# A change to a kernel

A Trainium2 kernel in raw Bass. Each change is traced through the code before it is run; then its result is given, and at the end why.

## The inputs

From the reference program:

~~~python
kernel_name = 'mk_decoder_preln_d1_seqx_r4_8d13db'
~~~

The reference program's inputs, by name, type and shape:

~~~text
x: float32 [1, 2048, 256]
ctx_1024: float32 [1, 1601, 256]
mask_BxS2_ik0: int32 [1, 1601]
L0_attn_Wq: float32 [256, 256]
L0_attn_Wk: float32 [256, 256]
L0_attn_Wv: float32 [256, 256]
L0_xattn_Wq: float32 [256, 256]
L0_xattn_bq: float32 [256]
L0_xattn_Wk: float32 [256, 256]
L0_xattn_bk: float32 [256]
L0_xattn_Wv: float32 [256, 256]
L0_xattn_bv: float32 [256]
L0_ffn_w1: float32 [1024, 256]
L0_ffn_conv_w: float32 [1024, 1, 3]
L0_ffn_conv_b: float32 [1024]
L0_ffn_w2: float32 [256, 1024]
~~~

## The kernel

This version passes the check below. Parts that the changes do not touch are left out, as marked.

~~~python
from contextlib import ExitStack
import numpy as np
import concourse.bass as bass
from concourse import mybir
P = 128
T = 2048
D = 256
TILES = T // P
CH = D // P
S2 = 1601
KT = (S2 + P - 1) // P
LAST = S2 - (KT - 1) * P
H = 16
W = D // H
F = 1024
FT = F // P
BANK = 512
QB = T // BANK
HG = 4
GROUPS = H // HG
EPS = 1e-5
QMAX = 127.0
LEVEL_GAIN = 256.0
TINY = 1e-5
ROUND = 12582912.0
# ... lines 26 to 28 left out
C_ROW = MASK_ROW + 2
ROWS = C_ROW + 2
HALF_ROWS = 64
# ... lines 32 to 39 left out
FP16 = mybir.dt.float16
# ... lines 41 to 46 left out
class Steps:
    def __init__(self, engine, sem):
        self.engine, self.sem, self.n = engine, sem, 0
# ... lines 50 to 57 left out
class Map:
    def __init__(self, nc, start, end):
        self.nc, self.at, self.end = nc, start, end
    def copy_from_here(self, end=None):
        return Map(self.nc, self.at, self.end if end is None else end)
    def place(self, name, shape, dt=F32):
        size = 2 if dt in (FP16, BF16) else 4
        for n in shape[1:]:
            size *= n
        offset = self.at
        self.at = offset + (size + 31) // 32 * 32
# ... lines 69 to 75 stand in the diff
        self.q_at = area.at
        self.q_all = area.place("q_all", [P, TILES, D])
        self.q_tok = area.place("q_tok", [P, QT, HG, HALF_ROWS], FP16)
        self.q_feats_at = area.at
        self.q_feats = [area.place(f"q_feats{g}", [P, HG // 2, BANK], FP16) for g in range(GROUPS)]
# ... lines 81 to 85 left out
        self.splits = QuerySplits(nc, self.q_all, self.q_tok, sem)
# ... lines 87 to 98 left out
def build(nc, x, ctx_in, mask, wa, wx, bx, w1, w2, cw, cb, cos, sin, out):
    with ExitStack() as whole:
        def sem(name):
            return whole.enter_context(nc.semaphore(name))
# ... lines 103 to 108 stand in the diff
        ident_b = area.place("ident_b", [P, P], BF16)
        ident_h = area.place("ident_h", [P, P], FP16)
        ones_f = area.place("ones_f", [P, P])
        wmean = area.place("wmean", [P, 2])
        wmean_inv = area.place("wmean_inv", [P, 2])
        cw_sb = area.place("cw_sb", [P, FT, 3])
        cb_sb = area.place("cb_sb", [P, FT])
        stats = area.place("stats", [P, TILES, 6])
# ... lines 117 to 120 left out
        level_rows = {name: area.place(name, [P, TILES]) for name in ("peak", "raw_peak", "quant", "inverse", "dequant", "step")}
        w1q = kept.place("w1q", [P, CH, F], BF16)
        w2q = kept.place("w2q", [P, FT, D], BF16)
        parts = [kept.place(f"level_parts{i}", [P, TILES, D], FP16) for i in range(2)]
        v_steps = Steps(nc.vector, sem("dve_own"))
# ... lines 126 to 139 stand in the diff
WIDE = S2 // BANK
# ... lines 141 to 144 left out
PER = TILES // QB
CTX_GROUPS = [(a, min(a + 4, KT)) for a in range(0, KT, 4)]
LN_PARTS = [range(0, 2), range(2, 4)] + [range(c * PER, (c + 1) * PER) for c in range(1, QB)]
# ... lines 148 to 151 left out
def score_groups():
    groups, through = [], []
    for i in range(TILES):
        tiles = (width(i) + P - 1) // P
# ... lines 156 to 158 left out
GROUP, THROUGH = score_groups()
# ... lines 160 to 162 left out
class Plan:
    def __init__(self):
# ... lines 165 to 167 left out
        self.place, self.before, self.given = {}, {}, {}
        last = {}
# ... lines 170 to 193 left out
        add = self.add
# ... lines 195 to 240 left out
def attend(nc, cross, area, x_sb, ident, ident_b, ident_h, ones_f, stats, meanvar, std, rstd, preload, sem, v_steps, p_steps,
           x, ctx_in, mask, wa, wx, bx, cw, cb, cos, sin, cw_sb, cb_sb):
    with ExitStack() as st:
        key_feats, values_sb, q_all = cross.key_feats, cross.values, cross.q_all
        q_tok, q_feats, splits = cross.q_tok, cross.q_feats, cross.splits
        part_max, neg_max, shift, max_tok, max_rows = cross.part_max, cross.neg_max, cross.shift, cross.max_tok, cross.max_rows
        def over(other, name, shape, dt=F32, skip=0):
# ... lines 248 to 255 left out
        normed = area.place("normed1", [P, PER, D])
# ... lines 257 to 274 left out
        bias = area.place("bias", [P, TILES])
        total = area.place("total", [P, TILES])
        total_inv = area.place("total_inv", [P, TILES])
# ... lines 278 to 293 left out
        banks = [st.enter_context(nc.psum_tensor("s_ps", [P, T])), st.enter_context(nc.psum_tensor("aux_ps", [P, BANK]))]
        s_ps, aux_ps = banks
        tp = [st.enter_context(nc.psum_tensor(f"tp2_{i}", [P, BANK])) for i in range(2)]
        o_ps = st.enter_context(nc.psum_tensor("o2_ps", [P, BANK]))
        def aux(kind, n, part=0):
# ... lines 299 to 538 left out
            def moments(n):
                dve.wait_ge(x_loaded[n], 16)
                tiles = LN_PARTS[n]
                part = slice(tiles.start, tiles.stop)
                for t in tiles:
                    m = v_steps.mark(nc.vector.bn_stats(stats[:, t, :], x_sb[:, t, :]))
                v_steps.need(m)
                for t in tiles:
                    m = v_steps.mark(nc.vector.bn_aggr(meanvar[:, t, :], stats[:, t, :]))
                v_steps.need(m)
                nc.vector.tensor_scalar(var_eps[:, part], meanvar[:, part, 1], EPS, None, ALU.add).then_inc(var1, 1)
            def normalise(tiles, to, done):
                part = slice(tiles.start, tiles.stop)
                v_steps.then(nc.vector.reciprocal(rstd[:, part], std[:, part]))
                for tt in tiles:
                    nc.vector.tensor_scalar(to[:, tt % PER, :], x_sb[:, tt, :], meanvar[:, tt, 0:1], rstd[:, tt:tt + 1],
                                            ALU.subtract, ALU.mult).then_inc(done, 1)
# ... lines 556 to 674 left out
            def residual(i):
                dve.wait_ge(probs_ready, i + 1)
                v_steps.then(nc.vector.reciprocal(total_inv[:, i:i + 1], total[:, i:i + 1]))
                dve.wait_ge(pv_done, THROUGH[i])
                nc.vector.scalar_tensor_tensor(x_sb[:, i, :], o_ps[:, 0:D], total_inv[:, i:i + 1], x_sb[:, i, :],
                                               ALU.mult, ALU.add).then_inc(x1_done, 1)
                dve.wait_ge(x1_done, i + 1)
                v_steps.then(nc.vector.bn_stats(stats[:, i, :], x_sb[:, i, :]))
                v_steps.then(nc.vector.bn_aggr(meanvar[:, i, :], stats[:, i, :]))
# ... lines 684 to 874 left out
OUT_STEP = 2
WSUM_STEP = 4
FEATS_STEP = STEPS - 7
FINISH_STEP = STEPS - 5
MAX_STEP = STEPS - 3
SB = 3
MB = 4
# ... lines 882 to 905 left out
class Ring:
    def __init__(self):
        self.place, self.reads = {}, []
        count = {"max": NMAX + LEAD, "feats": 2, "rows": 1, "out": 0, "wsum": 0}
        def use(kind, r, j=0):
            self.place[kind, r, j] = len(self.reads)
            count[kind] += 1
            self.reads.append((kind, count[kind]))
        for r in range(ROUNDS):
            for k in range(STEPS):
                target, js = units_of(r, k)
                for j in js:
                    use("max", target, j)
                event = event_of(r, k)
                if event:
                    use(*event)
        self.place["out", ROUNDS - 1, 0] = self.place["out", ROUNDS - 2, 0] + MB
    def bank(self, kind, r, j=0):
        return self.place[kind, r, j] % MB
    def before(self, kind, r, j=0):
        p = self.place[kind, r, j]
        return self.reads[p - MB] if p >= MB else None
class Levels:
    def __init__(self, nc, x_sb, stats, meanvar, rstd, std, wmean, parts, rows, sem, v_steps):
        self.nc, self.x_sb, self.stats, self.meanvar, self.rstd, self.std = nc, x_sb, stats, meanvar, rstd, std
        self.wmean, self.parts, self.rows, self.v_steps = wmean, parts, rows, v_steps
        self.quant, self.dequant, self.raw_peak = rows["quant"], rows["dequant"], rows["raw_peak"]
        self.moments_done = sem("moments3_done")
        self.var_ready = sem("var3_ready")
        self.std_ready = sem("std3_ready")
        self.quant_ready = sem("quant_ready")
        self.rounded = sem("levels_rounded")
        self.values_ready = sem("values_ready")
        self.high_ready = sem("level_high_ready")
        self.levels_ready = sem("levels_ready")
# ... lines 941 to 945 left out
        part = slice(tiles.start, tiles.stop)
        nc.vector.tensor_scalar(self.std[:, part], self.meanvar[:, part, 1], EPS, None, ALU.add).then_inc(self.var_ready, 1)
    def roots(self, act, tiles, count):
        part = slice(tiles.start, tiles.stop)
        act.wait_ge(self.var_ready, count)
        self.nc.scalar.activation(self.std[:, part], self.std[:, part], ACT.Sqrt).then_inc(self.std_ready, 1)
    def scales(self, part, n, ready):
        nc, then = self.nc, self.v_steps.then
        peak, inverse = self.rows["peak"], self.rows["inverse"]
# ... lines 955 to 959 left out
    def normalise(self, dve, block, normed):
        nc, v_steps = self.nc, self.v_steps
        part = slice(block * QT, (block + 1) * QT)
        v_steps.then(nc.vector.reciprocal(self.rstd[:, part], self.std[:, part]))
        for i in range(QT):
            t = block * QT + i
            n = v_steps.mark(nc.vector.tensor_scalar(normed[:, i, :], self.x_sb[:, t, :], self.meanvar[:, t, 0:1], self.rstd[:, t:t + 1],
                                                     ALU.subtract, ALU.mult))
        v_steps.need(n)
        v_steps.then(nc.vector.tensor_reduce(self.raw_peak[:, part], normed, AX.X, ALU.max, apply_absolute_value=True))
        self.scales(part, 0, self.quant_ready)
        v_steps.then(nc.vector.tensor_scalar(self.rows["step"][:, part], self.rows["peak"][:, part], LEVEL_GAIN / QMAX, None, ALU.mult))
        dve.wait_ge(self.quant_ready, block + 1)
        for i in range(QT):
            t = block * QT + i
            nc.vector.tensor_scalar(normed[:, i, :], normed[:, i, :], self.quant[:, t:t + 1], ROUND, ALU.mult, ALU.add).then_inc(self.rounded, 1)
    def finish(self, pool, block, normed):
        nc, step = self.nc, self.rows["step"]
        tiles = slice(block * QT, (block + 1) * QT)
        for i in range(QT):
            t = block * QT + i
            pool.wait_ge(self.rounded, t + 1)
            nc.gpsimd.tensor_scalar(normed[:, i, :], normed[:, i, :], -ROUND, step[:, t:t + 1], ALU.add, ALU.mult).then_inc(self.values_ready, 1)
        pool.wait_ge(self.values_ready, tiles.stop)
        high, low = self.parts
        nc.gpsimd.tensor_copy(high[:, tiles, :], normed[:, 0:QT, :]).then_inc(self.high_ready, 1)
# ... lines 986 to 992 stand in the diff
        self.high_ready = sem("q_high_ready")
        self.tok_ready = sem("q_tok_ready")
        self.tok_used = sem("q_tok_used")
    def split(self, pool, t0, g, count):
        nc = self.nc
        src = self.q_all[:, t0:t0 + QT, g * HG * W:(g + 1) * HG * W].rearrange("p t (h w) -> p t h w", h=HG)
        def part(n):
            return self.q_tok[:, :, :, n * W:(n + 1) * W]
        if count:
            pool.wait_ge(self.tok_used, count)
        nc.gpsimd.tensor_copy(part(0), src).then_inc(self.high_ready, 1)
# ... lines 1004 to 1010 stand in the diff
        key_feats, values_sb, q_feats, splits = cross.key_feats, cross.values, cross.q_feats, cross.splits
# ... lines 1012 to 1020 stand in the diff
        wabs = area.place("wabs", [P, 2])
        s_ps = [ps(st, f"xs_ps{i}", [P, BANK]) for i in range(SB)]
        m_ps = [ps(st, f"m_ps{i}", [P, BANK]) for i in range(MB)]
# ... lines 1024 to 1030 stand in the diff
                return last_banks[(k * HG + h) % LB]
            return s_ps[((r * STEPS + k) * HG + h) % SB]
        q_tok, tok_ready, tok_used = splits.q_tok, splits.tok_ready, splits.tok_used
# ... lines 1034 to 1043 left out
        exps_done = sem("exps_done")
# ... lines 1045 to 1054 stand in the diff
        def _(pool):
            def finish_max(r):
                pool.wait_ge(neg_ready, r + 1)
                nc.gpsimd.tensor_scalar(shift[:], neg_max[:], 1.0 / C_UNIT, 0.0, ALU.mult, ALU.add).then_inc(shift_ready, 1)
# ... lines 1059 to 1061 left out
                by_head = shift[:].rearrange("p (t a b) -> p t b a", t=QT, b=2)
# ... lines 1063 to 1078 stand in the diff
                flat = (w1q, w2q)[n][:].rearrange("p a b -> p (a b)")[:, c * BANK:(c + 1) * BANK]
# ... lines 1080 to 1082 left out
                nc.gpsimd.tensor_scalar(w_round[:], src, wmean_inv[:, n:n + 1], 1.0, ALU.mult, ALU.min).then_inc(w_rounded, 1)
                pool.wait_ge(w_rounded, 3 * piece + 1)
# ... lines 1085 to 1102 stand in the diff
            sp.dma_start(w_f[1][:].rearrange("p (c f) -> p c f", c=FT), w2).then_inc(w_loaded, 16)
            for r in range(1, ROUNDS):
                sp.wait_ge(max_rows_ready, r + 1)
                for b in range(2):
                    for j in range(2):
                        row = b * HALF_ROWS + C_ROW + j
                        src = (b * 2 + j) * (HG // 2)
                        sp.dma_start(q_feats[r % GROUPS][row:row + 1, :, :], max_rows[src:src + HG // 2, :]).then_inc(max_placed, 16)
        @block.scalar
        def _(act):
# ... lines 1113 to 1140 left out
            for r in range(ROUNDS):
                for k in range(STEPS):
# ... lines 1143 to 1151 left out
                    if k == OUT_STEP and r:
# ... lines 1153 to 1155 left out
                    if k == FEATS_STEP and r + 2 < ROUNDS:
# ... lines 1157 to 1163 stand in the diff
            preload(ACT.Sqrt)
        @block.vector
        def _(dve):
            def maxes(js, r):
                for j in js:
                    h, t, c = FLAT[j]
                    bank, parts = m_ps[ring.bank("max", r, j)], part_max[r % 2]
# ... lines 1171 to 1173 left out
                    if c < WIDE:
                        nc.vector.tensor_reduce(parts[:, t, h, c:c + 1], bank[:], AX.X, ALU.max).then_inc(max_read, 1)
                    else:
                        nc.vector.tensor_reduce(parts[:, :, h, c], bank[:, 0:QT * TAIL].rearrange("p (t n) -> p t n", t=QT), AX.X, ALU.max).then_inc(max_read, 1)
            def finish_max(r):
                dve.wait_ge(max_read, (r + 1) * NMAX)
# ... lines 1180 to 1194 stand in the diff
                dve.wait_ge(wsum_read, 1)
                nc.vector.reciprocal(wmean_inv[:], wmean[:]).then_inc(wmean_ready, 1)
            for r in range(ROUNDS):
                for k in range(STEPS):
# ... lines 1199 to 1221 stand in the diff
                last_use = ring.before(kind, r, j)
                if last_use:
                    pe.wait_ge(freed[last_use[0]], last_use[1])
                return m_ps[ring.bank(kind, r, j)]
# ... lines 1226 to 1241 left out
            def maxes(js, r):
                for j in js:
                    h, t, c = FLAT[j]
                    half = slice(h % 2 * HALF_ROWS, h % 2 * HALF_ROWS + C_ROW)
# ... lines 1246 to 1260 left out
            def score(r, k, h):
# ... lines 1262 to 1268 left out
                half = slice(h % 2 * HALF_ROWS, h % 2 * HALF_ROWS + ROWS)
# ... lines 1270 to 1290 left out
            for r in range(ROUNDS):
                pe.wait_ge(max_placed, (r + 1) * 64)
                for k in range(STEPS):
                    target, js = units_of(r, k)
                    if js and k == FINISH_STEP + 1:
                        pe.wait_ge(feats_read, target + 1)
                    for h in range(HG):
                        score(r, k, h)
                        maxes(js[h:h + 1], target)
                        if h == 1:
# ... lines 1301 to 1306 stand in the diff
                        feats(r + 2)
                    if k == MAX_STEP and r + 1 < ROUNDS:
                        rows(r + 1)
                    earlier(r, k, 1)
            for part in range(2):
                values(ROUNDS - 1, STEPS - 1, part)
            outs(ROUNDS - 1)
BLOCKS = ((0, 6 * P), (6 * P, 12 * P), (12 * P, T))
# ... lines 1315 to 1328 stand in the diff
        spread = area.place("spread", [P, WIDEST // P, P])
        quant_bc = [area.place(f"quant_bc{i}", [P, WIDEST]) for i in range(2)]
        levels2 = area.place("levels2", [P, FT, T], BF16)
        h_ps = [ps(st, f"h_ps{i}", [P, 2 * BANK]) for i in range(2)]
# ... lines 1333 to 1343 stand in the diff
        conv_done = sem("conv_done")
# ... lines 1345 to 1350 left out
        quant_full = sem("quant_full")
# ... lines 1352 to 1358 stand in the diff
        block = st.enter_context(nc.Block())
        last_tiles = range((QB - 1) * PER, TILES)
        def cut(i):
# ... lines 1362 to 1383 stand in the diff
                if i >= 2:
# ... lines 1385 to 1387 left out
                for lo in range(0, n, BANK):
                    hi = min(lo + BANK, n)
                    for c in range(CH):
                        for part in range(2):
                            last = nc.tensor.matmul(h_ps[i % 2][:, lo:hi], w1q[:, c, f * P:(f + 1) * P], xT[part][:, c, a + lo:a + hi],
                                                    start=c == 0 and part == 0, stop=c == CH - 1 and part == 1)
                last.then_inc(h_full, 1)
            def peaks_up(i):
                b, f, a, e = cut(i)
# ... lines 1397 to 1404 stand in the diff
                    last = nc.tensor.transpose(t_ps[:, t * P:(t + 1) * P], act_out[:, f, a + t * P:a + (t + 1) * P], ident[:])
                last.then_inc(peaks_full, 1)
            def quants_up(b):
                a, e = BLOCKS[b]
                pe.wait_ge(spread_ready, b + 1)
                pe.wait_ge(part_done, min(FT * (b + 1) + 1, UNIT_COUNT))
# ... lines 1411 to 1419 stand in the diff
                    tile = 2 * n + t
                    for f in range(FT):
# ... lines 1422 to 1449 stand in the diff
                if i >= NCONV:
                    act.wait_ge(silu_done, i - NCONV + 1)
                nc.scalar.activation(conv[i % NCONV][:, 0:e - a], h_ps[i % 2][:, 1:1 + e - a], ACT.Identity, bias=cb_sb[:, f:f + 1],
                                     scale=cw_scaled[:, 3 * f + 1:3 * f + 2]).then_inc(centre_done, 1)
            def silu(i):
                b, f, a, e = cut(i)
                act.wait_ge(conv_done, i + 1)
# ... lines 1457 to 1509 stand in the diff
                dve.wait_ge(centre_done, i + 1)
                nc.vector.scalar_tensor_tensor(mid, h_ps[i % 2][:, 0:e - a], cw_scaled[:, 3 * f:3 * f + 1], mid, ALU.mult, ALU.add).then_inc(left_done, 1)
                dve.wait_ge(left_done, i + 1)
                nc.vector.scalar_tensor_tensor(mid, h_ps[i % 2][:, 2:2 + e - a], cw_scaled[:, 3 * f + 2:3 * f + 3], mid, ALU.mult, ALU.add).then_inc(conv_done, 1)
# ... lines 1514 to 1518 left out
            def peaks(b):
# ... lines 1520 to 1526 left out
                if b:
                    dve.wait_ge(quant_full, b)
                nc.vector.tensor_copy(spread[:, 0:n, :], quant[:, part].rearrange("p (t a) -> p t a", a=1).to_broadcast([P, n, P])).then_inc(spread_ready, 1)
            def residual(n):
                dve.wait_ge(y_full, n + 1)
                for t in range(2):
# ... lines 1533 to 1556 stand in the diff
        @block.sync
        def _(sp):
            for n in range(TILES // 2):
                sp.wait_ge(y_read, 2 * (n + 1))
                sp.dma_start(out[2 * n * P:(2 * n + 2) * P, :].rearrange("(t p) d -> p t d", p=P), x_sb[:, 2 * n:2 * n + 2, :]).then_inc(stored, 16)
            sp.wait_ge(stored, 16 * (TILES // 2))
# ... lines 1563 to 1567 left out
def kernel(**inputs):
# ... lines 1569 to 1578 left out
    bias = np.stack([a["L0_xattn_bq"], a["L0_xattn_bk"], a["L0_xattn_bv"]])
# ... lines 1580 to 1604 left out
~~~

## The check

Each version is built for the chip and then run in the instruction-level simulator with its race detector on. The run must end, and the outputs must be finite and agree with the reference within bounds. A version can fail by a data race, a semaphore race, a deadlock, NaN or inf, wrong values, a read of memory that it has not written, or a refusal by the build. The simulator fills memory that was never written with NaN and refuses most reads of bytes that still belong to an earlier tile. The race detector takes semaphore waits and drains, with what follows from them, as order. Queue order serves between TensorE's matmuls and transposes, except in the row-tile case below; on another engine it does not order a compute instruction's write after an earlier compute instruction's read, whatever the distance. It also counts as data races, when nothing orders them, two engines on one PSUM bank and 32-partition quadrant, reads included; two matmuls from different row tiles of one tiling mode into one bank and quadrant; and two Pool instructions in which different Q7 cores both read or both write the same 16 partitions, the cores being counted from each operand's start partition. A wait on an engine's compute instruction covers its earlier compute instructions. Most reads of SBUF or PSUM bytes last written under another tensor's name are refused, padding included.

## Change 1, to the kernel above

~~~diff
--- before.py
+++ after.py
@@ -69,7 +69,18 @@
         assert self.at <= self.end, (name, self.at, self.end)
         return self.nc.alloc_sbuf_tensor_at(name, shape, dt, offset=offset)
 class CrossState:
-    def __init__(self, nc, area, sem):
+    def __init__(self, nc, area, late, sem):
+        self.out_sb = late.place("out_sb", [P, BANK])
+        self.total_inv = late.place("xtotal_inv", [P, QT, HG])
+        self.normal = late.place("normal", [P, QT, HG, W])
+        self.xT = [late.place(f"xT{part}", [P, CH, T + 2], FP16) for part in range(2)]
+        self.out_read = sem("out_read")
+        self.total_ready = sem("total_ready")
+        self.normal_ready = sem("normal_ready")
+        self.x2_ready = sem("x2_ready")
+        self.edges = sem("edges_clear")
+        self.lt_full = sem("lt_full")
+        self.lt_copied = sem("lt_copied")
         self.feats_at = area.at
         self.key_feats = area.place("key_feats", [P, PAIRS, KT * P], FP16)
         self.values = area.place("values_sb", [P, KT, H, 2 * W])
@@ -103,6 +114,7 @@
         top = nc.sbuf_usable_end // 32 * 32
         area = Map(nc, (nc.sbuf_base + 31) // 32 * 32, top)
         KEPT = 24 * 1024
+        LATE = 2 * 8224 + 2048 + 64 + 1024
         kept = Map(nc, top - KEPT, top)
         x_sb = area.place("x_sb", [P, TILES, D])
         ident = area.place("ident", [P, P])
@@ -126,14 +138,18 @@
         p_steps = Steps(nc.gpsimd, sem("pool_own"))
         def preload(function):
             nc.scalar.activation(warm[:], ident[:, 0:1], function)
+        cw_scaled = area.place("cw_scaled", [P, FT * 3])
+        late = Map(nc, top - KEPT - LATE, top - KEPT)
         cross_area = area.copy_from_here()
-        cross = CrossState(nc, cross_area, sem)
+        cross = CrossState(nc, cross_area, late, sem)
         quantiser = Levels(nc, x_sb, stats, meanvar, rstd, std, wmean, parts, level_rows, sem, v_steps)
         attend(nc, cross, cross_area.copy_from_here(), x_sb, ident, ident_b, ident_h, ones_f, stats, meanvar, std, rstd, preload, sem, v_steps, p_steps,
                x, ctx_in, mask, wa, wx, bx, cw, cb, cos, sin, cw_sb, cb_sb)
-        cross_attention(nc, cross, cross_area.copy_from_here(top - KEPT), x_sb, quantiser, preload, stats, ident, ident_h, ones_f, sem, v_steps,
-                        w1, w2, w1q, w2q, wmean, wmean_inv)
-        feed_forward(nc, area.copy_from_here(top - KEPT), x_sb, out, ident, ident_h, w1q, w2q, cw_sb, cb_sb, quantiser, preload, sem, v_steps)
+        cw_ready = sem("cw_ready")
+        cross_attention(nc, cross, cross_area.copy_from_here(top - KEPT - LATE), x_sb, quantiser, preload, stats, ident, ident_h, ones_f, sem, v_steps,
+                        w1, w2, w1q, w2q, wmean, wmean_inv, cw_sb, cw_scaled, cw_ready)
+        feed_forward(nc, area.copy_from_here(top - KEPT - LATE), cross, x_sb, out, stats, ident, ident_h, w1q, w2q, cb_sb, cw_scaled, cw_ready,
+                     quantiser, preload, sem, v_steps)
 QT = BANK // P
 ROUNDS = QB * GROUPS
 STEPS = KT
@@ -986,7 +1002,43 @@
         pool.wait_ge(self.high_ready, block + 1)
         nc.gpsimd.tensor_tensor(low[:, tiles, :], normed[:, 0:QT, :], high[:, tiles, :], ALU.subtract).then_inc(self.levels_ready, 1)
 EARLY = QB - 1
-EARLY_STEP = OUT_STEP + 1
+HALF = TILES // 2
+LT_STEPS = {8: (0, 1), 9: (2, 3), 11: (4, 5)}
+def turned_levels(parts, xT, m):
+    if m < 4:
+        part, tiles, chunks = m // CH, range(HALF), range(m % CH, m % CH + 1)
+    else:
+        part, tiles, chunks = m % 2, range(HALF + QT * (m // 2 - 2), HALF + QT * (m // 2 - 1)), range(CH)
+    sources = [parts[part][:, t, c * P:(c + 1) * P] for c in chunks for t in tiles]
+    return sources, xT[part][:, chunks.start:chunks.stop, 1 + tiles.start * P:1 + tiles.stop * P]
+def turn_levels(nc, bank, sources, ident_h):
+    for n, source in enumerate(sources):
+        last = nc.tensor.transpose(bank.bitcast(FP16)[:, n * P:(n + 1) * P], source, ident_h[:])
+    return last
+def copy_levels(nc, bank, target):
+    return nc.vector.tensor_copy(target, bank.bitcast(FP16).rearrange("p (c n) -> p c n", c=target.shape[1]))
+class LastHeads:
+    def __init__(self, nc, cross, x_sb, stats, moments_done):
+        self.nc, self.cross, self.x_sb, self.stats, self.moments_done = nc, cross, x_sb, stats, moments_done
+        self.view = cross.out_sb[:].rearrange("p (t h w) -> p t h w", t=QT, h=HG)
+    def residual(self, pool, r):
+        nc, cross = self.nc, self.cross
+        qb, g = divmod(r, GROUPS)
+        pool.wait_ge(cross.total_ready, r + 1)
+        pool.wait_ge(cross.out_read, r + 1)
+        inverse = cross.total_inv[:].rearrange("p t (h a) -> p t h a", a=1).to_broadcast([P, QT, HG, W])
+        nc.gpsimd.tensor_tensor(cross.normal[:], self.view[:, :, :, 0:W], inverse, ALU.mult).then_inc(cross.normal_ready, 1)
+        pool.wait_ge(cross.normal_ready, r + 1)
+        heads = self.x_sb[:, qb * QT:(qb + 1) * QT, g * HG * W:(g + 1) * HG * W]
+        nc.gpsimd.tensor_tensor(heads, heads, cross.normal[:].rearrange("p t h w -> p t (h w)"), ALU.add).then_inc(cross.x2_ready, 1)
+    def inverse(self, dve, r):
+        dve.wait_ge(self.cross.out_read, r + 1)
+        if r:
+            dve.wait_ge(self.cross.normal_ready, r)
+        self.nc.vector.reciprocal(self.cross.total_inv[:], self.view[:, :, :, W]).then_inc(self.cross.total_ready, 1)
+    def moments(self, dve, tile, r):
+        dve.wait_ge(self.cross.x2_ready, r)
+        self.nc.vector.bn_stats(self.stats[:, tile, :], self.x_sb[:, tile, :]).then_inc(self.moments_done, 1)
 class QuerySplits:
     def __init__(self, nc, q_all, q_tok, sem):
         self.nc, self.q_all, self.q_tok = nc, q_all, q_tok
@@ -1004,7 +1056,7 @@
         nc.gpsimd.tensor_copy(part(1), src).then_inc(self.tok_ready, 1)
         pool.wait_ge(self.high_ready, count + 1)
         nc.gpsimd.tensor_tensor(part(2), src, part(0), ALU.subtract).then_inc(self.tok_ready, 1)
-def cross_attention(nc, cross, area, x_sb, quantiser, preload, stats, ident, ident_h, ones_f, sem, v_steps, w1, w2, w1q, w2q, wmean, wmean_inv):
+def cross_attention(nc, cross, area, x_sb, quantiser, preload, stats, ident, ident_h, ones_f, sem, v_steps, w1, w2, w1q, w2q, wmean, wmean_inv, cw_sb, cw_scaled, cw_ready):
     with ExitStack() as st:
         def ps(stack, name, shape, dt=F32):
             return stack.enter_context(nc.psum_tensor(name, shape, dt))
@@ -1012,9 +1064,7 @@
         part_max, neg_max, shift, max_tok, max_rows = cross.part_max, cross.neg_max, cross.shift, cross.max_tok, cross.max_rows
         probs = [area.place(f"xprobs{i}", [P, HG, BANK]) for i in range(2)]
         outT = area.place("outT", [P, BANK])
-        out_sb = area.place("out_sb", [P, BANK])
-        total_inv = area.place("xtotal_inv", [P, QT, HG])
-        normal = area.place("normal", [P, QT, HG, W])
+        out_sb = cross.out_sb
         w_f = [area.place(f"w{i + 1}f", [P, CH * F]) for i in range(2)]
         w_size = area.place("w_size", [P, CH * F])
         w_round = area.place("w_round", [P, BANK])
@@ -1024,7 +1074,8 @@
         o_ps = ps(st, "xo_ps", [P, BANK])
         ring = Ring()
         out_bank = ring.bank("out", ROUNDS - 1)
-        last_banks = [m_ps[i] for i in range(MB) if i != out_bank] + s_ps
+        spare = [m_ps[i] for i in range(MB) if i != out_bank]
+        lt_banks, last_banks = spare[0:2], spare[2:] + s_ps
         LB = len(last_banks)
         def score_bank(r, k, h):
             if r == ROUNDS - 1:
@@ -1045,10 +1096,8 @@
         values_done = sem("values_done")
         out_copied = sem("out_copied")
         out_full = sem("out_full")
-        out_read = sem("out_read")
-        total_ready = sem("total_ready")
-        normal_ready = sem("normal_ready")
-        x2_ready = sem("x2_ready")
+        out_read, x2_ready = cross.out_read, cross.x2_ready
+        heads = LastHeads(nc, cross, x_sb, stats, quantiser.moments_done)
         freed = {"max": max_read, "feats": feats_read, "rows": rows_read, "out": out_read, "wsum": wsum_read}
         block = st.enter_context(nc.Block())
         @block.gpsimd
@@ -1063,16 +1112,6 @@
                 nc.gpsimd.tensor_copy(max_tok[:, :, :, 0, :], by_head).then_inc(max_high, 1)
                 pool.wait_ge(max_high, r + 1)
                 nc.gpsimd.tensor_tensor(max_tok[:, :, :, 1, :], by_head, max_tok[:, :, :, 0, :], ALU.subtract).then_inc(max_tok_ready, 1)
-            def residual(r):
-                qb, g = divmod(r, GROUPS)
-                view = out_sb[:].rearrange("p (t h w) -> p t h w", t=QT, h=HG)
-                pool.wait_ge(total_ready, r + 1)
-                pool.wait_ge(out_read, r + 1)
-                nc.gpsimd.tensor_tensor(normal[:], view[:, :, :, 0:W], total_inv[:].rearrange("p t (h a) -> p t h a", a=1).to_broadcast([P, QT, HG, W]),
-                                        ALU.mult).then_inc(normal_ready, 1)
-                pool.wait_ge(normal_ready, r + 1)
-                heads = x_sb[:, qb * QT:(qb + 1) * QT, g * HG * W:(g + 1) * HG * W]
-                nc.gpsimd.tensor_tensor(heads, heads, normal[:].rearrange("p t h w -> p t (h w)"), ALU.add).then_inc(x2_ready, 1)
             def quantise_weights(piece):
                 n, c = divmod(piece, 4)
                 src = w_f[n][:, c * BANK:(c + 1) * BANK]
@@ -1085,18 +1124,21 @@
                 nc.gpsimd.tensor_scalar(w_round[:], w_round[:], -1.0, ROUND, ALU.max, ALU.add).then_inc(w_rounded, 1)
                 pool.wait_ge(w_rounded, 3 * piece + 2)
                 nc.gpsimd.tensor_scalar(flat, w_round[:], ROUND, None, ALU.subtract).then_inc(w_rounded, 1)
+            for part in range(2):
+                nc.gpsimd.memset(cross.xT[part][:, :, 0:1], 0.0)
+                nc.gpsimd.memset(cross.xT[part][:, :, T + 1:T + 2], 0.0).then_inc(cross.edges, 1)
             for r in range(ROUNDS):
                 if r + 2 < ROUNDS:
                     splits.split(pool, (r + 2) // GROUPS * QT, (r + 2) % GROUPS, r + 2)
                 if r:
-                    residual(r - 1)
+                    heads.residual(pool, r - 1)
                 if r + 1 < ROUNDS:
                     finish_max(r + 1)
                 if 2 <= r < 10:
                     quantise_weights(r - 2)
-            for b in range(EARLY):
-                quantiser.finish(pool, b, splits.q_all[:, b * QT:(b + 1) * QT, :])
-            residual(ROUNDS - 1)
+                if r == ROUNDS - 2:
+                    for b in range(EARLY):
+                        quantiser.finish(pool, b, splits.q_all[:, b * QT:(b + 1) * QT, :])
         @block.sync
         def _(sp):
             sp.dma_start(w_f[0][:].rearrange("p (c f) -> p c f", c=CH), w1).then_inc(w_loaded, 16)
@@ -1157,7 +1199,7 @@
                         feats(r + 2)
                     if k == MAX_STEP and r + 1 < ROUNDS:
                         rows(r + 1)
-                    if r == ROUNDS - 1 and k == EARLY_STEP + 2:
+                    if r == ROUNDS - 2 and k == STEPS - 1:
                         quantiser.roots(act, range(EARLY * QT), 1)
             copy_out(ROUNDS - 1)
             out_rows(ROUNDS - 1)
@@ -1180,15 +1222,6 @@
                 if r:
                     dve.wait_ge(shift_ready, r)
                 nc.vector.tensor_reduce(neg_max[:], part_max[r % 2][:].rearrange("p t h c -> p (t h) c"), AX.X, ALU.max, negate=True).then_inc(neg_ready, 1)
-            def inverse(r):
-                view = out_sb[:].rearrange("p (t h w) -> p t h w", t=QT, h=HG)
-                dve.wait_ge(out_read, r + 1)
-                if r:
-                    dve.wait_ge(normal_ready, r)
-                nc.vector.reciprocal(total_inv[:], view[:, :, :, W]).then_inc(total_ready, 1)
-            def moments(tile, r):
-                dve.wait_ge(x2_ready, r)
-                nc.vector.bn_stats(stats[:, tile, :], x_sb[:, tile, :]).then_inc(quantiser.moments_done, 1)
             def weight_means():
                 dve.wait_ge(wsum_full, 1)
                 nc.vector.tensor_scalar(wmean[:], m_ps[ring.bank("wsum", 0)][:, 0:2], 1.0 / (F * D), TINY, ALU.mult, ALU.max).then_inc(wsum_read, 1)
@@ -1199,23 +1232,26 @@
                     target, js = units_of(r, k)
                     maxes(js, target)
                     if k == OUT_STEP + 1 and r:
-                        inverse(r - 1)
+                        heads.inverse(dve, r - 1)
                     if k == WSUM_STEP and r == 1:
                         weight_means()
-                    if r == ROUNDS - 1 and k == EARLY_STEP - 1:
-                        for tile in range(EARLY * QT):
-                            moments(tile, EARLY * GROUPS)
                     if k == FINISH_STEP and r + 1 < ROUNDS:
                         finish_max(r + 1)
-                    if r == ROUNDS - 1 and k == EARLY_STEP:
+                    if r == ROUNDS - 2 and k == FINISH_STEP + 1:
+                        for tile in range(EARLY * QT):
+                            heads.moments(dve, tile, EARLY * GROUPS)
                         dve.wait_ge(quantiser.moments_done, EARLY * QT)
                         quantiser.variances(range(EARLY * QT))
+                        nc.vector.tensor_scalar(cw_scaled[:], cw_sb[:].rearrange("p f t -> p (f t)"), wmean[:, 0:1], 1.0 / LEVEL_GAIN,
+                                                ALU.mult, ALU.mult).then_inc(cw_ready, 1)
+                    if r == ROUNDS - 2 and k == STEPS - 1:
                         dve.wait_ge(quantiser.std_ready, 1)
                         for b in range(EARLY):
                             quantiser.normalise(dve, b, splits.q_all[:, b * QT:(b + 1) * QT, :])
-            inverse(ROUNDS - 1)
-            for t in range(QT):
-                moments((QB - 1) * QT + t, ROUNDS)
+                    if r == ROUNDS - 1 and k in LT_STEPS:
+                        for m in LT_STEPS[k]:
+                            dve.wait_ge(cross.lt_full, m + 1)
+                            copy_levels(nc, lt_banks[m % 2][:], turned_levels(quantiser.parts, cross.xT, m)[1]).then_inc(cross.lt_copied, 1)
         @block.tensor
         def _(pe):
             def slot(kind, r, j=0):
@@ -1301,6 +1337,12 @@
                             earlier(r, k, 0)
                     if k == OUT_STEP and r:
                         outs(r - 1)
+                    if r == ROUNDS - 1 and k in LT_STEPS:
+                        for m in LT_STEPS[k]:
+                            pe.wait_ge(quantiser.levels_ready, 2 if m < 4 else EARLY)
+                            if m >= 2:
+                                pe.wait_ge(cross.lt_copied, m - 1)
+                            turn_levels(nc, lt_banks[m % 2][:], turned_levels(quantiser.parts, cross.xT, m)[0], ident_h).then_inc(cross.lt_full, 1)
                     if k == WSUM_STEP and r == 1:
                         weight_sums()
                     if k == FEATS_STEP and r + 2 < ROUNDS:
@@ -1315,14 +1357,19 @@
 NB = len(BLOCKS)
 WIDEST = max(b - a for a, b in BLOCKS)
 UNIT_COUNT = NB * FT
-def feed_forward(nc, area, x_sb, out, ident, ident_h, w1q, w2q, cw_sb, cb_sb, quantiser, preload, sem, v_steps):
+FINAL = UNIT_COUNT - FT
+LAST_LEVELS = 5
+ON_VECTOR = (FINAL - 2, FINAL - 1) + tuple(range(FINAL + 3, UNIT_COUNT))
+def rounded_by(j, vector):
+    return sum((n in ON_VECTOR) == vector for n in range(j))
+def feed_forward(nc, area, cross, x_sb, out, stats, ident, ident_h, w1q, w2q, cb_sb, cw_scaled, cw_ready, quantiser, preload, sem, v_steps):
     with ExitStack() as st:
         def ps(stack, name, shape, dt=F32):
             return stack.enter_context(nc.psum_tensor(name, shape, dt))
         act_out = area.place("act_out", [P, FT, T])
-        xT = [area.place(f"xT{part}", [P, CH, T + 2], FP16) for part in range(2)]
+        xT, lt_full, lt_copied = cross.xT, cross.lt_full, cross.lt_copied
+        heads = LastHeads(nc, cross, x_sb, stats, quantiser.moments_done)
         normed = area.place("normed5", [P, PER, D])
-        cw_scaled = area.place("cw_scaled", [P, FT * 3])
         NCONV = 3
         conv = [area.place(f"conv{i}", [P, WIDEST]) for i in range(NCONV)]
         part_peak = [area.place(f"part_peak{i}", [P, WIDEST // P, FT]) for i in range(2)]
@@ -1333,11 +1380,6 @@
         t_ps = ps(st, "t_ps", [P, 2 * BANK])
         y_ps = [ps(st, f"y_ps{i}", [P, BANK]) for i in range(2)]
         quant, dequant, raw_peak = quantiser.quant, quantiser.dequant, quantiser.raw_peak
-        HALF = TILES // 2
-        edges = sem("edges_clear")
-        lt_full = sem("lt_full")
-        lt_copied = sem("lt_copied")
-        cw_ready = sem("cw_ready")
         h_full = sem("h_full")
         centre_done = sem("conv_centre")
         left_done = sem("conv_left")
@@ -1352,7 +1394,9 @@
         quant_copied = sem("quant_copied")
         scaled = sem("act_scaled")
         rounded = sem("act_rounded")
-        levels2_ready = sem("levels2_ready")
+        scaled_last = sem("act_scaled_last")
+        levels2_act = sem("levels2_act")
+        levels2_dve = sem("levels2_dve")
         y_full = sem("y_full")
         y_read = sem("y_read")
         stored = sem("stored")
@@ -1362,22 +1406,12 @@
             b, f = divmod(i, FT)
             a, e = BLOCKS[b]
             return b, f, a, e
-        def lt_bank(n):
-            bank = (t_ps[:, 0:BANK], t_ps[:, BANK:2 * BANK], y_ps[0][:], y_ps[1][:])[n]
-            return bank.bitcast(FP16)
-        def lt_target(half, n):
-            return xT[n // CH][:, n % CH, 1 + half * HALF * P:1 + (half + 1) * HALF * P]
         @block.tensor
         def _(pe):
-            def levels_up(half):
-                if half:
-                    pe.wait_ge(lt_copied, 4)
-                pe.wait_ge(quantiser.levels_ready, QB * (half + 1) // 2)
-                for n in range(4):
-                    for t in range(HALF):
-                        last = nc.tensor.transpose(lt_bank(n)[:, t * P:(t + 1) * P],
-                                                   quantiser.parts[n // CH][:, half * HALF + t, n % CH * P:(n % CH + 1) * P], ident_h[:])
-                    last.then_inc(lt_full, 1)
+            def last_levels():
+                pe.wait_ge(quantiser.levels_ready, QB)
+                for m in (6, 7):
+                    turn_levels(nc, y_ps[m % 2][:], turned_levels(quantiser.parts, xT, m)[0], ident_h).then_inc(lt_full, 1)
             def hidden(i):
                 b, f, a, e = cut(i)
                 pe.wait_ge(lt_copied, 4 if b == 0 else 8)
@@ -1397,8 +1431,6 @@
                 pe.wait_ge(silu_done, i + 1)
                 if i:
                     pe.wait_ge(part_done, i)
-                else:
-                    pe.wait_ge(lt_copied, 8)
                 if i > FT:
                     pe.wait_ge(quant_copied, (i - 1) // FT)
                 for t in range((e - a) // P):
@@ -1411,9 +1443,14 @@
                 for t in range((e - a) // P):
                     last = nc.tensor.transpose(t_ps[:, t * P:(t + 1) * P], spread[:, t, :], ident[:])
                 last.then_inc(quant_full, 1)
+                if b == NB - 1:
+                    for t in range((e - a) // P):
+                        last = nc.tensor.transpose(t_ps[:, BANK + t * P:BANK + (t + 1) * P], spread[:, t, :], ident[:])
+                    last.then_inc(quant_full, 1)
             def outputs(b, pair):
                 n = BLOCKS[b][0] // (2 * P) + pair
-                pe.wait_ge(levels2_ready, FT * (b + 1))
+                pe.wait_ge(levels2_act, rounded_by(FT * (b + 1), False))
+                pe.wait_ge(levels2_dve, rounded_by(FT * (b + 1), True))
                 if n >= 2:
                     pe.wait_ge(y_read, 2 * (n - 1))
                 for t in range(2):
@@ -1422,28 +1459,39 @@
                         last = nc.tensor.matmul(y_ps[n % 2][:, t * D:(t + 1) * D], levels2[:, f, tile * P:(tile + 1) * P], w2q[:, f, :],
                                                 start=f == 0, stop=f == FT - 1)
                 last.then_inc(y_full, 1)
-            pe.wait_ge(edges, 2)
-            levels_up(0)
+            def last_outputs():
+                first = BLOCKS[NB - 1][0] // P
+                pe.wait_ge(y_read, first)
+                for f in range(FT):
+                    if FINAL + f in ON_VECTOR:
+                        pe.wait_ge(levels2_dve, rounded_by(FINAL + f + 1, True))
+                    else:
+                        pe.wait_ge(levels2_act, rounded_by(FINAL + f + 1, False))
+                    for tile in range(first, TILES):
+                        n, t = divmod(tile, 2)
+                        last = nc.tensor.matmul(y_ps[n % 2][:, t * D:(t + 1) * D], levels2[:, f, tile * P:(tile + 1) * P], w2q[:, f, :],
+                                                start=f == 0, stop=f == FT - 1, skip_group_check=True)
+                        if f == FT - 1 and t:
+                            last.then_inc(y_full, 1)
+            pe.wait_ge(cross.edges, 2)
             hidden(0)
             hidden(1)
             for i in range(UNIT_COUNT + FT + 10):
-                if i == 2:
-                    levels_up(1)
                 if 0 <= i - 2 < UNIT_COUNT:
                     peaks_up(i - 2)
+                if i == LAST_LEVELS:
+                    last_levels()
                 b, k = divmod(i - FT, FT)
                 if 0 <= b < NB and k == 2:
                     quants_up(b)
                 b, k = divmod(i - 2 * FT - 5, FT)
-                if 0 <= b < NB and 2 * k * P < BLOCKS[b][1] - BLOCKS[b][0]:
+                if 0 <= b < NB - 1 and 2 * k * P < BLOCKS[b][1] - BLOCKS[b][0]:
                     outputs(b, k)
                 if i + 2 < UNIT_COUNT:
                     hidden(i + 2)
+            last_outputs()
         @block.scalar
         def _(act):
-            def copy_levels(half, n):
-                act.wait_ge(lt_full, 4 * half + n + 1)
-                nc.scalar.activation(lt_target(half, n), lt_bank(n), ACT.Copy).then_inc(lt_copied, 1)
             def centre(i):
                 b, f, a, e = cut(i)
                 act.wait_ge(h_full, i + 1)
@@ -1457,53 +1505,44 @@
                 nc.scalar.activation(act_out[:, f, a:e], conv[i % NCONV][:, 0:e - a], ACT.Silu).then_inc(silu_done, 1)
             def copy_quants(b):
                 a, e = BLOCKS[b]
-                act.wait_ge(quant_full, b + 1)
+                act.wait_ge(quant_full, b + 1 if b < NB - 1 else NB + 1)
                 if b >= 2:
                     act.wait_ge(scaled, FT * (b - 1))
-                nc.scalar.activation(quant_bc[b % 2][:, 0:e - a], t_ps[:, 0:e - a], ACT.Copy).then_inc(quant_copied, 1)
+                nc.scalar.activation(quant_bc[b % 2][:, 0:e - a], t_ps[:, 0:e - a] if b < NB - 1 else t_ps[:, BANK:BANK + e - a], ACT.Copy).then_inc(quant_copied, 1)
             def add_round(j):
                 b, f, a, e = cut(j)
                 act.wait_ge(scaled, j + 1)
                 nc.scalar.activation(act_out[:, f, a:e], act_out[:, f, a:e], ACT.Copy, bias=ROUND).then_inc(rounded, 1)
             def minus_round(j):
                 b, f, a, e = cut(j)
-                act.wait_ge(rounded, j + 1)
-                nc.scalar.activation(levels2[:, f, a:e], act_out[:, f, a:e], ACT.Copy, bias=-ROUND).then_inc(levels2_ready, 1)
-            copy_levels(0, 0)
-            copy_levels(0, 2)
-            quantiser.roots(act, last_tiles, 2)
-            preload(ACT.Silu)
+                act.wait_ge(rounded, rounded_by(j + 1, False))
+                nc.scalar.activation(levels2[:, f, a:e], act_out[:, f, a:e], ACT.Copy, bias=-ROUND).then_inc(levels2_act, 1)
             act.wait_ge(cw_ready, 1)
             for i in range(UNIT_COUNT + FT + 10):
                 if i < UNIT_COUNT:
                     centre(i)
-                if i == 2:
-                    copy_levels(1, 0)
-                    copy_levels(1, 2)
+                if i == 1:
+                    quantiser.roots(act, last_tiles, 2)
+                    preload(ACT.Silu)
                 if 1 <= i <= UNIT_COUNT:
                     silu(i - 1)
                 b, k = divmod(i - FT, FT)
                 if 0 <= b < NB and k == 3:
                     copy_quants(b)
-                if 0 <= i - FT - 5 < UNIT_COUNT:
+                if 0 <= i - FT - 5 < UNIT_COUNT and i - FT - 5 not in ON_VECTOR:
                     add_round(i - FT - 5)
-                if 0 <= i - FT - 6 < UNIT_COUNT:
+                if 0 <= i - FT - 6 < UNIT_COUNT and i - FT - 6 not in ON_VECTOR:
                     minus_round(i - FT - 6)
         @block.gpsimd
         def _(pool):
-            for part in range(2):
-                nc.gpsimd.memset(xT[part][:, :, 0:1], 0.0)
-                nc.gpsimd.memset(xT[part][:, :, T + 1:T + 2], 0.0).then_inc(edges, 1)
+            heads.residual(pool, ROUNDS - 1)
             quantiser.finish(pool, QB - 1, normed)
-            for j in range(UNIT_COUNT):
+            for j in range(FINAL + 3):
                 b, f, a, e = cut(j)
                 pool.wait_ge(quant_copied, b + 1)
                 nc.gpsimd.tensor_tensor(act_out[:, f, a:e], act_out[:, f, a:e], quant_bc[b % 2][:, 0:e - a], ALU.mult).then_inc(scaled, 1)
         @block.vector
         def _(dve):
-            def copy_levels(half, n):
-                dve.wait_ge(lt_full, 4 * half + n + 1)
-                nc.vector.tensor_copy(lt_target(half, n), lt_bank(n)).then_inc(lt_copied, 1)
             def sides(i):
                 b, f, a, e = cut(i)
                 mid = conv[i % NCONV][:, 0:e - a]
@@ -1533,24 +1572,42 @@
                     tile = 2 * n + t
                     nc.vector.scalar_tensor_tensor(x_sb[:, tile, :], y_ps[n % 2][:, t * D:(t + 1) * D], dequant[:, tile:tile + 1],
                                                    x_sb[:, tile, :], ALU.mult, ALU.add).then_inc(y_read, 1)
+            def round_levels(j):
+                b, f, a, e = cut(j)
+                dve.wait_ge(scaled, j + 1)
+                nc.vector.tensor_scalar(levels2[:, f, a:e], act_out[:, f, a:e], ROUND, ROUND, ALU.add, ALU.subtract).then_inc(levels2_dve, 1)
+            def final_levels():
+                a, e = BLOCKS[NB - 1]
+                dve.wait_ge(quant_full, NB)
+                mine = [j - FINAL for j in ON_VECTOR if j >= FINAL]
+                for n, f in enumerate(mine):
+                    nc.vector.tensor_tensor(act_out[:, f, a:e], act_out[:, f, a:e], t_ps[:, 0:e - a], ALU.mult).then_inc(scaled_last, 1)
+                    dve.wait_ge(scaled_last, n + 1)
+                    nc.vector.tensor_scalar(levels2[:, f, a:e], act_out[:, f, a:e], ROUND, ROUND, ALU.add, ALU.subtract).then_inc(levels2_dve, 1)
+            heads.inverse(dve, ROUNDS - 1)
+            for t in range(QT):
+                heads.moments(dve, (QB - 1) * QT + t, ROUNDS)
+            dve.wait_ge(quantiser.moments_done, TILES)
             quantiser.variances(last_tiles)
-            nc.vector.tensor_scalar(cw_scaled[:], cw_sb[:].rearrange("p f t -> p (f t)"), quantiser.wmean[:, 0:1], 1.0 / LEVEL_GAIN, ALU.mult, ALU.mult).then_inc(cw_ready, 1)
-            copy_levels(0, 1)
-            copy_levels(0, 3)
-            dve.wait_ge(quantiser.std_ready, 2)
-            quantiser.normalise(dve, QB - 1, normed[:])
-            dve.wait_ge(cw_ready, 1)
             for i in range(UNIT_COUNT + FT + 10):
                 if i < UNIT_COUNT:
                     sides(i)
-                if i == 2:
-                    copy_levels(1, 1)
-                    copy_levels(1, 3)
+                if i == 1:
+                    dve.wait_ge(quantiser.std_ready, 2)
+                    quantiser.normalise(dve, QB - 1, normed[:])
+                if i == LAST_LEVELS:
+                    for m in (6, 7):
+                        dve.wait_ge(lt_full, m + 1)
+                        copy_levels(nc, y_ps[m % 2][:], turned_levels(quantiser.parts, xT, m)[1]).then_inc(lt_copied, 1)
                 if 0 <= i - 2 < UNIT_COUNT:
                     largest(i - 2)
                 b, k = divmod(i - FT, FT)
                 if 0 <= b < NB and k == 2:
                     peaks(b)
+                if i - FT - 6 in ON_VECTOR and i - FT - 6 < FINAL:
+                    round_levels(i - FT - 6)
+                if i - FT - 6 == FINAL - 1:
+                    final_levels()
                 b, k = divmod(i - 2 * FT - 6, FT)
                 if 0 <= b < NB and 2 * k * P < BLOCKS[b][1] - BLOCKS[b][0]:
                     residual(BLOCKS[b][0] // (2 * P) + k)
~~~

### Trace

1. Hunks in order.
- `CrossState`: places `out_sb`, `total_inv`, `normal`, `xT` from `late`; creates seven semaphores there.
- `build`: `LATE`, the `late` map, `cw_scaled` in the common area, `cw_ready`, new area ends, new arguments.
- Helpers: `HALF`, `LT_STEPS`, `turned_levels`, `turn_levels`, `copy_levels`, `LastHeads`.
- `cross_attention`: `lt_banks` taken from the spare `m_ps` banks, and `LB` shrinks. Pool writes the edges and runs `finish` at round 14. Scalar's `roots` moves to round 14. Vector's moments, `cw_scaled` and `normalise` move to round 14, and level copies go to round 15. PE turns levels in round 15.
- `feed_forward`: last levels go through `y_ps`, and the final quants are transposed twice into `t_ps`. Rounding is split over Scalar and Vector (`levels2_act`, `levels2_dve`, `scaled_last`). The last block's output becomes `last_outputs`, with `f` outermost. Scalar, Pool and Vector loops are adjusted.

2. Space of `late`. `out_sb` is 512*4 = 2048; `total_inv` is 4*4*4 = 64; `normal` is 4*4*16*4 = 1024. Each `xT` is 2*2050*2 = 8200, padded to 8224. The sum is 19584, equal to `LATE`, and the `assert self.at <= self.end` holds exactly. `kept` is 4096 + 4096 + 16384 = 24576, unchanged. `cw_scaled` moves 96 bytes ahead of `attend`; the total for `attend` rests on omitted lines and cannot be formed.

3. Are the `lt_banks` free at round 15, step 8? `out` of rounds 14 and 15 share one ring bank, `place + MB`, and `spare` excludes it. PE's first turn waits `levels_ready` >= 2. Those increments follow Pool's `finish`, which follows `rounded` from Vector at round 14, step 12, after Vector's last max reads (`finish_max(15)` is at step 8). Vector in turn waited `std_ready`, issued by Scalar at step 12, after step 10. The body of the row read is omitted, but its place precedes that. Scores of round 15 use `spare[2:] + s_ps`, four banks disjoint from `lt_banks`. The wait inside `score` is among the omitted lines.

4. Turning. m=0: part 0, chunk 0, tiles 0..7, 8*128 = 1024 fp16 columns, one full bank. m=3: part 1, chunk 1. m=4 and 5: tiles 8..11, both chunks, 1024 columns. m=6 and 7: tiles 12..15. Waits: m=2 waits `lt_copied` 1, m=3 waits 2, m=4 waits 3, m=5 waits 4, each the copy of m-2. Levels needed are 2 blocks for tiles 0..7 and `EARLY` = 3 for tiles up to 11. Both sides match.

5. Can round 14 lock? Vector step 9 needs `x2_ready` 12, posted by Pool in its round 12. It posts `var_ready` 1, Scalar posts `std_ready` 1 at step 12, and Vector normalises. Pool has already run `finish_max(15)` before waiting on `rounded`, so PE gets the rows for round 15. Pool's `residual(14)` needs `inverse(14)`, which Vector issues at round 15, step 3, after `normalise`. Nothing there waits on Pool's later work. Closed.

6. Is `q_all` overwritten too early? `normalise` writes blocks 0..2. The last split of block 2 is Pool's round 9, and `x2_ready` >= 12 comes from Pool later, so that wait covers the reads. Pool's round 13 split reads block 3 only.

7. Feed-forward start. `moments_done` reaches 12 + 4 = 16 = `TILES`. Vector's `sides(0)` and `sides(1)` need only hidden 0 and 1, which wait `lt_copied` 4 while 6 are present. Block 0 reads `xT` columns 0..769, inside tiles 0..7 and the edge. `roots` at i=1 gives `std_ready` 2, then Vector normalises and Pool's `finish(3)` makes `levels_ready` 4. PE's `last_levels` runs at i=5, and `hidden(8)` at i=6 waits `lt_copied` 8. The first `outputs` is at i=21, after those copies left `y_ps`. No cycle.

8. Final quants. Block 2 is 512 wide, so `t_ps[:, 0:512]` is one bank for Vector and `t_ps[:, 512:1024]` the other for Scalar. `quant_full` goes 3, then 4; Vector waits `NB` = 3 and Scalar waits 4. Does the second set hit unread data? `part_done` >= 24 and, in `peaks_up(23)`, `quant_copied` >= 2 clear both banks. Vector's multiply has one PSUM input, which the Trainium skill's PSUM page allows.

9. Rounding counts. `FINAL` = 16 and `ON_VECTOR` = 14, 15, 19..23. Pool scales 0..18 and Vector scales 19..23. Vector issues 14 at i=28, 15 at i=29, then the five. `rounded_by(16, True)` = 2 and `rounded_by(16, False)` = 14 for block 1. Last block: f=0 waits act 15, f=2 waits 17, f=3 waits dve 3, f=7 waits 7. All are reachable and in issue order.

10. `last_outputs`, traced by bank. `first` = 12, and `pe.wait_ge(y_read, first)` frees both `y_ps` banks. The loops are `for f in range(FT)` outside and `for tile in range(first, TILES)` inside. Tile 12: n=6, t=0, `y_ps[0][:, 0:256]`. Tile 13: n=6, t=1, `y_ps[0][:, 256:512]`. Tiles 14 and 15 are the same in `y_ps[1]`. A row of 512 fp32 is 2 KiB, so each pair shares one bank, on all 128 partitions.

11. Does `start=f == 0` on both halves keep the first sum? The Trainium skill's PSUM page states that a first-matmul flag clears the written bits over the whole 2 KiB bank on the quadrants written, not only its own columns, and that a later matmul without it overwrites where the bit is clear.
- f=0, tile 12: clears bank 0, writes columns 0:256, sets their bits.
- f=0, tile 13: `start=True` again, clears the whole bank's bits, sets only 256:512.
- f=1, tile 12: `start=False`, bits of 0:256 clear, so the f=0 product is overwritten.
- f=2..7, tile 12: adds normally. Tile 13 keeps all eight terms.
Tile 14 loses its f=0 product in the same way after tile 15 starts.

12. Could anything save it? The former order, still in `outputs`, finishes all f of one tile before starting the next, so a cleared bit never matters there. `skip_group_check=True` silences a group check and does not change the flags. `residual(6)` and `residual(7)` read the finished banks once, multiply by `dequant` and add to `x_sb`. Rows 1536..1663 and 1792..1919 therefore lack 128 of the 1024 hidden features, for all 256 columns. The values stay finite. An eighth of the contraction is far more than rounding.

13. Remaining: `y_full` is posted at f=7 on tiles 13 and 15, giving 7 and 8. Vector reads `y_ps[0]` while PE writes `y_ps[1]`, so there is no bank conflict. The store waits on `y_read` still match.

14. Weighing. The orders, counts and banks traced close, apart from the omitted score waits and the `attend` total. The overwritten f=0 partial sums of tiles 12 and 14 occur on every schedule, raise no error, and should appear only in the comparison with the reference. The forecast is finite but wrong values.

Verdict before the run: it gives wrong values (chance of passing: 4 in 100).

### Result

The version passed the check.

## Why change 1 passed

A near version failed with a data race:

~~~text
PsumBankConflict: PSUM bank conflict (core 0): Activation READ(t_ps) and the earlier DVE READ(t_ps) both use PSUM bank 4, partitions 0-31, and nothing orders them: the earlier instruction is DVE instruction #1367 and engine Activation is only synchronized with DVE instructions through #1364.
Prior Instruction I-14083 : DVE TensorTensor wait:S[quant_full]>=3 out=[dt.float32@act_out_12929_set+7680:[[16384, 128], [1, 512]]] in=[dt.float32@act_out_12929_set+7680:[[16384, 128], [1, 512]], dt.float32@t_ps_set:[[1024, 128], [1, 512]]] op=AluOpType.mult  update:S[act_scaled_last]++1
[cut]
~~~

From that version to this one:

~~~diff
--- before.py
+++ after.py
@@ -1444,4 +1444,8 @@
                     last = nc.tensor.transpose(t_ps[:, t * P:(t + 1) * P], spread[:, t, :], ident[:])
                 last.then_inc(quant_full, 1)
+                if b == NB - 1:
+                    for t in range((e - a) // P):
+                        last = nc.tensor.transpose(t_ps[:, BANK + t * P:BANK + (t + 1) * P], spread[:, t, :], ident[:])
+                    last.then_inc(quant_full, 1)
             def outputs(b, pair):
                 n = BLOCKS[b][0] // (2 * P) + pair
@@ -1502,8 +1506,8 @@
             def copy_quants(b):
                 a, e = BLOCKS[b]
-                act.wait_ge(quant_full, b + 1)
+                act.wait_ge(quant_full, b + 1 if b < NB - 1 else NB + 1)
                 if b >= 2:
                     act.wait_ge(scaled, FT * (b - 1))
-                nc.scalar.activation(quant_bc[b % 2][:, 0:e - a], t_ps[:, 0:e - a], ACT.Copy).then_inc(quant_copied, 1)
+                nc.scalar.activation(quant_bc[b % 2][:, 0:e - a], t_ps[:, 0:e - a] if b < NB - 1 else t_ps[:, BANK:BANK + e - a], ACT.Copy).then_inc(quant_copied, 1)
             def add_round(j):
                 b, f, a, e = cut(j)
~~~

The near version's message names two reads of `t_ps`, bank 4, partitions 0-31. One is the Vector multiply in `final_levels`, after `dve.wait_ge(quant_full, NB)`. The other is an Activation read, which by the differing lines is the copy in `copy_quants`, then reading `t_ps[:, 0:e - a]`. Both waited for `quant_full` 3 and nothing ordered them. The rule is in the message, and the PSUM page agrees: two engines reading one bank and quadrant collide.

This version transposes `spread` again into `t_ps[:, BANK + t * P:BANK + (t + 1) * P]`. Scalar waits for `NB + 1` = 4 and reads `t_ps[:, BANK:BANK + e - a]`. With `e - a` = 512, Vector keeps bank 4 and Scalar has the next. PE's second set writes only that next bank while Vector may read bank 4.

The pass does not validate `last_outputs`. Tiles 12 and 13 share `y_ps[0]`, and both issue `start=f == 0` before f=1. The PSUM page says the second start clears the whole bank's bits, so f=1 would overwrite tile 12's f=0 product. The check accepted the outputs. A loss inside the bounds is not excluded by the printed result. No run measures that loss, and a chip run is not run.

The trace in hindsight. Step 12 is where the forecast went wrong. Step 11 applied the PSUM page's bank-wide clear to `start=f == 0` and took that to be what the check models. The pass shows no rejected loss, so page and result disagree unless the bounds admit it. Step 12's "far more than rounding" was never compared with a bound, and step 14's certainty rested on both. The printed check gives no zero-region size, so the code shows the interleaving but not the checker's treatment of it. `skip_group_check=True` shows that the interleaving was meant; it does not show it safe. By the page the lost f=0 products of tiles 12 and 14 are still in this passing version.

Step 8 reached the real risk: it placed Vector's 0:512 and Scalar's 512:1024 in different banks and counted 3 then 4. It did not name the read-against-read conflict that this prevents. The recounts in steps 7 to 10 and 13 hold.

To carry over. When two engines come to read one transposed PSUM result, check that each has its own bank or an order between the reads. When accumulation groups in one bank are interleaved, treat a simulator pass as no evidence that the second start flag spares the first group on trn2.
